# A change to a kernel

A Trainium2 kernel in raw Bass for eight cores. Each change is traced through the code before it is run; then its result is given, and at the end why.

## The inputs

From the reference program:

~~~python
kernel_name = 'mk_sandwich_d1_jaxref_2048_9138f5'
~~~

The reference program's inputs, by name, type and shape, before any split over the cores:

~~~text
L0_attn_hidden_states: float32 [4, 2048, 2048]
L0_attn_wq_a: float32 [2048, 64]
L0_attn_q_a_norm_w: float32 [64]
L0_attn_wq_b: float32 [64, 2048]
L0_attn_wkv_a: float32 [2048, 128]
L0_attn_kv_a_norm_w: float32 [64]
L0_attn_wkv_b: float32 [64, 2048]
L0_attn_wo: float32 [1024, 2048]
L0_ffn_W: float32 [2048, 2048]
L0_ffn_b: float32 [2048]
L0_ffn_lora_A: float32 [8, 16, 2048]
L0_ffn_lora_B: float32 [8, 2048, 16]
L0_ffn_gate_w: float32 [8, 2048]
L0_ffn_gate_b: float32 [8]
~~~

## The kernel

This version passes the check below. Parts that the changes do not touch are left out, as marked.

~~~python
import contextlib
import math
import numpy as np
import concourse.bass as bass
import concourse.mybir as mybir
from concourse.bass_utils import run_bass_kernel_spmd
F32 = mybir.dt.float32
BF16 = mybir.dt.bfloat16
AF = mybir.ActivationFunctionType
ALU = mybir.AluOpType
AX = mybir.AxisListType
D = 2048
SEQ = 2048
NB = 4
NH = 16
RT_F = 16
RT_O = 8
NQ = 1024
NE = 6
LAG = 3
SCALE = 128.0 ** -0.5
EPS_LN = 1e-5
EPS_RMS = 1e-6
ACT_PRJ = [9 * (rt + 1) if rt < RT_O else 9 * RT_O + 5 * (rt - RT_O + 1) for rt in range(RT_F)]
def _yarn_cos_sin(seq_len=SEQ, dim=64):
    ROPE_BASE, FACTOR = 10000.0, 40.0
    BETA_FAST, BETA_SLOW = 32.0, 1.0
    ORIG_MAX, MSCALE = 4096, 0.707
    def mscale(scale, m=1.0):
        if scale <= 1:
            return 1.0
        return 0.1 * m * math.log(scale) + 1.0
# ... lines 33 to 35 left out
    def corr_dim(num_rot):
        return dim * math.log(ORIG_MAX / (num_rot * 2 * math.pi)) / (2 * math.log(ROPE_BASE))
# ... lines 38 to 52 left out
_PERM = np.arange(64).reshape(32, 2).T.reshape(64).copy()
_PERM_ROT = _PERM[(np.arange(64) + 32) % 64].copy()
class Ev:
    def __init__(self, st, nc, name):
        self.sem = st.enter_context(nc.semaphore(name))
        self.n = 0
    def after(self, inst):
        inst.then_inc(self.sem, 1)
        self.n += 1
        return self.n
def build_full():
    nc = bass.Bass("TRN2", target_bir_lowering=False)
    def din(name, shape):
        return nc.dram_tensor(name, shape, F32, kind="ExternalInput").ap()
# ... lines 67 to 77 left out
    bcat_d = din("bcat", [128, D])
    brow_d = din("brow", [1, D])
    gateb_d = din("gateb", [128, 8])
    cosk_d = din("cosk", [64, SEQ])
    sink_d = din("sink", [64, SEQ])
    ident_d = din("ident", [128, 128])
    ones_d = din("ones1", [1, 128])
    out_d = nc.dram_tensor("out", [NQ, D], F32, kind="ExternalOutput").ap()
    xmid_d = nc.dram_tensor("xmid", [NQ, D], F32, kind="Internal").ap()
    with contextlib.ExitStack() as ST:
        E = ST.enter_context
        def sem(name):
            return E(nc.semaphore(name))
        def sb(st, name, shape, dt=BF16):
            return st.enter_context(nc.sbuf_tensor(name, shape, dt))
        ident_b = sb(ST, "ident_b", [128, 128])
        ones_b = sb(ST, "ones_b", [1, 128])
        ones_f = sb(ST, "ones_f", [65, 1], F32)
        brow_b = sb(ST, "brow_b", [1, D])
        gateb_b = sb(ST, "gateb_b", [128, 8], F32)
        qnw_b = sb(ST, "qnw_b", [64, 1], F32)
        kvnw_b = sb(ST, "kvnw_b", [64, 1], F32)
        eps_b = sb(ST, "eps_b", [128, 1], F32)
        eps_r = sb(ST, "eps_r", [128, 1], F32)
        st6b = [sb(ST, f"st6b{i}", [128, 24], F32) for i in range(2)]
        mvb = [sb(ST, f"mvb{i}", [128, 2], F32) for i in range(2)]
        rstdb = [sb(ST, f"rstdb{i}", [128, 1], F32) for i in range(2)]
        Wt_sb = [sb(ST, f"Wt{t}", [128, D]) for t in range(8)]
        wo_b = sb(ST, "wo_b", [128, 8 * D])
        woL = [sb(ST, f"woL{p}", [128, NQ]) for p in range(8)]
        ST12 = contextlib.ExitStack()
        cT = sb(ST12, "cT", [128, SEQ])
        rqT = sb(ST12, "rqT", [64, NQ])
        Vsb = [sb(ST12, f"V{rt}", [128, 1040]) for rt in range(RT_F)]
        cosk_b = sb(ST12, "cosk_b", [64, SEQ])
        sink_b = sb(ST12, "sink_b", [64, SEQ])
        wqnt_b = sb(ST12, "wqnt_b", [64, NH * 64])
        wknt_b = sb(ST12, "wknt_b", [64, NH * 64])
        wqbaug_b = sb(ST12, "wqbaug_b", [64, NH * 192])
        ST1 = contextlib.ExitStack()
        wqkva_b = sb(ST1, "wqkva_b", [128, RT_F * 192])
        wkvbv_b = sb(ST1, "wkvbv_b", [64, NH * 64])
        xtmp = [sb(ST1, f"xtmp{i}", [128, D], F32) for i in range(3)]
        lnb = [sb(ST1, f"lnb{i}", [128, D]) for i in range(2)]
        slab = [sb(ST1, f"slab{i}", [128, D]) for i in range(2)]
        prj = [sb(ST1, f"prj{i}", [128, 192]) for i in range(2)]
        sqs = [sb(ST1, f"sqs{i}", [128, 64], F32) for i in range(2)]
        st6 = [sb(ST1, f"st6{i}", [128, 24], F32) for i in range(2)]
        mv = [sb(ST1, f"mv{i}", [128, 2], F32) for i in range(2)]
        rstd = [sb(ST1, f"rstd{i}", [128, 1], F32) for i in range(6)]
        nbias = [sb(ST1, f"nbias{i}", [128, 1], F32) for i in range(2)]
        kpF = sb(ST1, "kpF", [64, SEQ])
        krx = sb(ST1, "krx", [64, SEQ])
        psP = ST1.enter_context(nc.psum_tensor("psP", [128, 1024], F32))
        psC = ST1.enter_context(nc.psum_tensor("psC", [128, 512], F32))
        psQ = ST1.enter_context(nc.psum_tensor("psQ", [128, 512], F32))
        psV = [ST1.enter_context(nc.psum_tensor(f"psV{i}", [128, 1024], F32)) for i in range(2)]
        ST1.close()
        ST2 = contextlib.ExitStack()
        QX = [sb(ST2, f"QX{i}", [128, NQ]) for i in range(2)]
        eS = [sb(ST2, f"eS{i}", [128, NQ]) for i in range(NE)]
        O_s = sb(ST2, "O_s", [65, NQ], F32)
        recT_b = sb(ST2, "recT_b", [128, 8])
        u_s = sb(ST2, "u_s", [64, 512], F32)
        t_s = sb(ST2, "t_s", [64, 512], F32)
        psS = [ST2.enter_context(nc.psum_tensor(f"psS{i}", [128, 1024], F32)) for i in range(2)]
        psO = [ST2.enter_context(nc.psum_tensor(f"psO{i}", [128, 512], F32)) for i in range(3)]
        psPr = ST2.enter_context(nc.psum_tensor("psPr", [128, 512], F32))
        ST2.close()
        ST12.close()
        xre = [sb(ST, f"xre{i}", [128, D], F32) for i in range(2)]
        lnT2 = [sb(ST, f"lnT2_{q}", [128, D]) for q in range(RT_O)]
        xaT = sb(ST, "xaT", [128, RT_O * 128])
        agw_b = sb(ST, "agw_b", [128, RT_F * 136])
        st6c = [sb(ST, f"st6c{i}", [128, 24], F32) for i in range(2)]
        mvc = [sb(ST, f"mvc{i}", [128, 2], F32) for i in range(2)]
        rstdc = [sb(ST, f"rstdc{i}", [128, 1], F32) for i in range(2)]
        nbc = [sb(ST, f"nbc{i}", [128, 1], F32) for i in range(2)]
        lg = sb(ST, "lg", [128, 8], F32)
        m1 = sb(ST, "m1", [128, 1], F32)
# ... lines 158 to 174 left out
        psW = [STw.enter_context(nc.psum_tensor(f"psW{i}", [128, 2048], F32)) for i in range(2)]
        STw.close()
        STt = contextlib.ExitStack()
        psT2 = [STt.enter_context(nc.psum_tensor(f"psT2{i}", [128, 1024], F32)) for i in range(2)]
        psA2 = [STt.enter_context(nc.psum_tensor(f"psA2_{i}", [128, 512], F32)) for i in range(2)]
        psXT = STt.enter_context(nc.psum_tensor("psXT", [128, 512], F32))
        STt.close()
        psF = [ST.enter_context(nc.psum_tensor(f"psF{i}", [128, 2048], F32)) for i in range(2)]
        d_small, d_rope, d_wq = sem("d_small"), sem("d_rope"), sem("d_wq")
        d_wqk, d_wkvbv, d_ident = sem("d_wqk"), sem("d_wkvbv"), sem("d_ident")
        d_rows, d_wqkva = sem("d_rows"), sem("d_wqkva")
        d_x = [sem(f"d_x{i}") for i in range(3)]
        d_wo, d_agw, d_bcat = sem("d_wo"), sem("d_agw"), sem("d_bcat")
        d_wt = [sem(f"d_wt{t}") for t in range(RT_F)]
        d_xre = [sem(f"d_xre{i}") for i in range(2)]
        d_xmid = [sem(f"d_xmid{i}") for i in range(2)]
        d_xr2 = [sem(f"d_xr2{i}") for i in range(2)]
        d_out = [sem(f"d_out{i}") for i in range(2)]
        p_eps, p_V1 = sem("p_eps"), sem("p_V1")
        v_wq, v_stat, v_nb, v_slab = sem("v_wq"), sem("v_stat"), sem("v_nb"), sem("v_slab")
        a_lnrs, a_rstd, a_ln, a_slab = sem("a_lnrs"), sem("a_rstd"), sem("a_ln"), sem("a_slab")
        t_T, t_C, t_P, t_V = sem("t_T"), sem("t_C"), sem("t_P"), sem("t_V")
        v_ct, a_V, v_rope = sem("v_ct"), sem("a_V"), sem("v_rope")
        t_wqk, v_wqk, p_one = sem("t_wqk"), sem("v_wqk"), sem("p_one")
        t_S, t_O, t_Qa, t_Qb = sem("t_S"), sem("t_O"), sem("t_Qa"), sem("t_Qb")
        t_den, t_BC, a_exp = sem("t_den"), sem("t_BC"), sem("a_exp")
        v_qa, v_qx, v_oev, v_rec, v_wol = sem("v_qa"), sem("v_qx"), sem("v_oev"), sem("v_rec"), sem("v_wol")
        t_W, v_mvb, a_rb, v_res, v_mvc, a_rc = sem("t_W"), sem("v_mvb"), sem("a_rb"), sem("v_res"), sem("v_mvc"), sem("a_rc")
        v_nbc, a_ln2 = sem("v_nbc"), sem("a_ln2")
        t_T2, a_ev, v_ev, t_A = sem("t_T2"), sem("a_ev"), sem("v_ev"), sem("t_A")
        v_e2, a_e2, v_xaw, t_XT, v_xaT = sem("v_e2"), sem("a_e2"), sem("v_xaw"), sem("t_XT"), sem("v_xaT")
        t_F, v_mvf, a_rf, v_out = sem("t_F"), sem("v_mvf"), sem("a_rf"), sem("v_out")
        vs = Ev(ST, nc, "v_self")
        as_ = Ev(ST, nc, "a_self")
        blk = E(nc.Block())
        @blk.sync
        def _sync(sp):
            for dst, src in ((qnw_b, qnw_d), (kvnw_b, kvnw_d), (gateb_b, gateb_d)):
                sp.dma_start(out=dst[:, :], in_=src[:, :]).then_inc(d_small, 16)
            for rt in range(RT_F):
                if rt >= 3:
# ... lines 216 to 221 left out
                    sp.wait_ge(d_xmid[q % 2], 16 * (q // 2))
                    sp.wait_ge(a_ln2, q - 1)
                sp.dma_start(out=xre[q % 2][:, :],
                             in_=x_full[q * 128:(q + 1) * 128, :]).then_inc(d_xre[q % 2], 16)
            for q in range(RT_O):
                sp.wait_ge(d_xmid[q % 2], 16 * (q // 2 + 1))
                if q < 2:
                    sp.wait_ge(d_xmid[q % 2], 16 * (RT_O // 2))
                    sp.wait_ge(a_ln2, RT_O)
                else:
                    sp.wait_ge(d_out[q % 2], 16 * (q // 2))
                sp.dma_start(out=xre[q % 2][:, :],
                             in_=xmid_d[q * 128:(q + 1) * 128, :]).then_inc(d_xr2[q % 2], 16)
        @blk.gpsimd
        def _pool(pl):
            pl.dma_start(out=cosk_b[:, :], in_=cosk_d[:, :]).then_inc(d_rope, 16)
            pl.dma_start(out=sink_b[:, :], in_=sink_d[:, :]).then_inc(d_rope, 16)
            pl.dma_start(out=wqbaug_b[:, :].rearrange("p (h c) -> p h c", c=192)[:, :, 64:192],
                         in_=wqbaug_d.rearrange("p (h c) -> p h c", c=128)).then_inc(d_wq, 16)
            pl.dma_start(out=wqnt_b[:, :], in_=wqnt_d[:, :]).then_inc(d_wqk, 16)
            pl.dma_start(out=wknt_b[:, :], in_=wknt_d[:, :]).then_inc(d_wqk, 16)
            pl.dma_start(out=wkvbv_b[:, :], in_=wkvbv_d[:, :]).then_inc(d_wkvbv, 16)
            pl.memset(eps_b[:, :], EPS_LN).then_inc(p_eps, 1)
            pl.memset(eps_r[:, :], EPS_RMS).then_inc(p_eps, 1)
            pl.memset(ones_f[:, :], 1.0).then_inc(p_one, 1)
            pl.dma_start(out=ident_b[:, :], in_=ident_d[:, :]).then_inc(d_ident, 16)
            pl.dma_start(out=ones_b[:, :], in_=ones_d[:, :]).then_inc(d_rows, 16)
            pl.dma_start(out=brow_b[:, :], in_=brow_d[:, :]).then_inc(d_rows, 16)
            pl.dma_start(out=wqkva_b[:, :].rearrange("p (t c) -> p t c", c=192),
                         in_=wqkva_d.rearrange("(t p) c -> p t c", p=128)).then_inc(d_wqkva, 16)
            for rt in range(RT_F):
                pl.memset(Vsb[rt][:, :], 1.0).then_inc(p_V1, 1)
            pl.wait_ge(v_rope, 1)
            pl.dma_start(out=wo_b[:, :].rearrange("p (t c) -> p t c", c=D),
                         in_=wo_d.rearrange("(t p) c -> p t c", p=128)).then_inc(d_wo, 16)
            for t in range(8):
                pl.dma_start(out=Wt_sb[t][:, :],
                             in_=wt_d[t * 128:(t + 1) * 128, :]).then_inc(d_wt[t], 16)
            pl.wait_ge(v_wol, 2 * NH)
            for t in range(8, RT_F):
                pl.dma_start(out=Wt_sb[t][:, :],
                             in_=wt_d[t * 128:(t + 1) * 128, :]).then_inc(d_wt[t], 16)
            pl.dma_start(out=agw_b[:, :].rearrange("p (t c) -> p t c", c=136),
                         in_=agw_d.rearrange("(t p) c -> p t c", p=128)).then_inc(d_agw, 16)
            for q in range(RT_O):
                pl.wait_ge(v_res, q + 1)
                pl.dma_start(out=xmid_d[q * 128:(q + 1) * 128, :],
                             in_=xre[q % 2][:, :]).then_inc(d_xmid[q % 2], 16)
            pl.wait_ge(t_T2, 4 * RT_O)
            pl.dma_start(out=bcat_b[:, :], in_=bcat_d[:, :]).then_inc(d_bcat, 16)
            for q in range(RT_O):
                pl.wait_ge(v_out, q + 1)
                pl.dma_start(out=out_d[q * 128:(q + 1) * 128, :],
                             in_=xre[q % 2][:, :]).then_inc(d_out[q % 2], 16)
            pl.wait_ge(d_out[0], 16 * (RT_O // 2))
            pl.wait_ge(d_out[1], 16 * (RT_O // 2))
        @blk.tensor
        def _tensor(te):
            def transposes(rt):
                i2 = rt % 2
                te.wait_ge(a_ln, rt + 1)
                for bi in range(4):
                    half = bi % 2
                    if half == 0 and 2 * rt + bi // 2 >= 1:
                        te.wait_ge(a_slab, 2 * rt + bi // 2)
                    if half == 1 and 2 * rt + bi // 2 >= 1:
                        te.wait_ge(v_slab, 2 * rt + bi // 2)
                    for t in range(4):
                        tt = bi * 4 + t
                        mm = te.matmul(psP[:, half * 512 + t * 128:half * 512 + (t + 1) * 128],
                                       lnb[i2][:, tt * 128:(tt + 1) * 128], ident_b[:, :],
                                       start=True, stop=True)
                    mm.then_inc(t_T, 1)
            def project(rt):
# ... lines 296 to 298 left out
                for g in range(4):
# ... lines 300 to 303 left out
                    for t in range(g * 4, (g + 1) * 4):
                        mm = te.matmul(psC[:, 0:192], slab[i2][:, t * 128:(t + 1) * 128],
                                       wqkva_b[:, t * 192:(t + 1) * 192], start=(t == 0),
                                       stop=(t == RT_F - 1), skip_group_check=True)
                mm.then_inc(t_C, 1)
            def flip(rt):
                i2 = rt % 2
                te.wait_ge(as_.sem, ACT_PRJ[rt])
                if rt >= 1:
                    te.wait_ge(v_ct, rt)
                mm = te.matmul(psQ[:, 0:128], prj[i2][:, 0:128], ident_b[:, :], start=True, stop=True)
                if rt < RT_O:
                    mm = te.matmul(psQ[0:64, 128:256], prj[i2][:, 128:192], ident_b[:, :],
                                   start=True, stop=True)
                mm.then_inc(t_P, 1)
            def values(rt):
                pv = psV[rt % 2]
                te.wait_ge(v_ct, rt + 1)
                if rt >= 2:
                    te.wait_ge(a_V, rt - 1)
                te.matmul(pv[:, 0:512], cT[0:64, rt * 128:(rt + 1) * 128], wkvbv_b[:, 0:512],
                          start=True, stop=True)
                te.matmul(pv[:, 512:1024], cT[0:64, rt * 128:(rt + 1) * 128], wkvbv_b[:, 512:1024],
                          start=True, stop=True).then_inc(t_V, 1)
            def merge_qk():
                te.wait_ge(d_wqk, 32)
                for h in range(NH):
                    mm = te.matmul(psV[0][0:64, h * 64:(h + 1) * 64], wqnt_b[:, h * 64:(h + 1) * 64],
                                   wknt_b[:, h * 64:(h + 1) * 64], start=True, stop=True)
                mm.then_inc(t_wqk, 1)
            te.wait_ge(d_ident, 16)
            for rt in range(RT_F):
# ... lines 336 to 344 left out
                if rt == 3:
                    te.wait_ge(d_wkvbv, 16)
                    te.wait_ge(v_wqk, 1)
                if rt >= 3:
                    values(rt - 3)
            project(RT_F - 1)
            flip(RT_F - 2)
            values(RT_F - 3)
            flip(RT_F - 1)
            values(RT_F - 2)
            values(RT_F - 1)
            def query_a(h, c):
                mm = te.matmul(psPr[:, :], wqbaug_b[:, h * 192:h * 192 + 128],
                               rqT[:, c * 512:(c + 1) * 512], start=True, stop=True)
                if c == 1:
                    mm._wait_ge(v_qx, 2 * h + 1)
                elif h == 1:
                    mm._wait_ge(v_qx, 2)
                elif h >= 3:
                    mm._wait_ge(v_wol, 2 * (h - 2))
                elif h == 2:
                    mm._wait_ge(v_qx, 4)
                mm.then_inc(t_Qa, 1)
            def query_b(h, c):
                te.matmul(psPr[0:64, :], wqbaug_b[:, h * 192 + 128:h * 192 + 192],
                          rqT[:, c * 512:(c + 1) * 512], start=True,
                          stop=True).then_inc(t_Qb, 1)._wait_ge(v_qa, 2 * h + c + 1)
            def den_flip(h):
                te.wait_ge(v_oev, 2 * h + 2)
                if h + 2 < NH:
                    te.wait_ge(v_qx, 2 * (h + 2) + 2)
                else:
                    te.wait_ge(v_wol, 2 * h)
                for c in range(8):
                    mm = te.matmul(psPr[:, c:c + 1], O_s[64:65, c * 128:(c + 1) * 128],
                                   ones_f[64:65, 0:1], start=True, stop=True)
                mm.then_inc(t_den, 1)
            def rec_spread(h, half):
                if half == 0:
                    te.wait_ge(v_rec, h + 1)
                else:
                    te.wait_ge(v_wol, 2 * h + 1)
                for c in range(4):
                    mm = te.matmul(psPr[0:64, c * 128:(c + 1) * 128],
                                   bass.AP(recT_b, 4 * half + c, [[8, 128], [0, 64]]),
                                   ident_b[:, :], start=True, stop=True)
                mm.then_inc(t_BC, 1)
            def scores(g):
                h, kt = divmod(g, RT_F)
                if kt == 0:
                    te.wait_ge(v_qx, 2 * h + 2)
                for c in range(2):
                    mm = te.matmul(psS[g % 2][:, c * 512:(c + 1) * 512],
                                   cT[:, kt * 128:(kt + 1) * 128],
                                   QX[h % 2][:, c * 512:(c + 1) * 512], start=True, stop=True)
                    if c == 0 and g >= 2:
                        mm._wait_ge(a_exp, g - 1)
                mm.then_inc(t_S, 1)
            def attend(g):
                h, kt = divmod(g, RT_F)
                for c in range(2):
                    i = 2 * h + c
                    mm = te.matmul(psO[i % 3][0:65, :], Vsb[kt][:, h * 65:(h + 1) * 65],
                                   eS[g % NE][:, c * 512:(c + 1) * 512], start=(kt == 0),
                                   stop=(kt == RT_F - 1), skip_group_check=True)
                    if kt == 0 and i >= 3:
                        mm._wait_ge(v_oev, i - 2)
                    if kt == RT_F - 1:
                        mm.then_inc(t_O, 1)
            te.wait_ge(v_wq, 1)
            te.wait_ge(p_one, 1)
            te.wait_ge(d_rows, 32)
            te.wait_ge(v_rope, 1)
            te.wait_ge(a_V, RT_F)
            query_a(0, 0)
            query_b(0, 0)
            query_a(0, 1)
            query_b(0, 1)
            for g in range(NH * RT_F):
                h, kt = divmod(g, RT_F)
                scores(g)
                if g >= LAG:
                    attend(g - LAG)
                if h + 1 < NH:
                    if kt == 0:
                        query_a(h + 1, 0)
                    if kt == 2:
                        query_b(h + 1, 0)
# ... lines 433 to 451 left out
            for q in range(RT_O):
                if q >= 2:
                    te.wait_ge(v_res, q - 1)
                for p in range(8):
                    for c in range(4):
                        mm = te.matmul(psW[q % 2][:, c * 512:(c + 1) * 512],
                                       woL[p][:, q * 128:(q + 1) * 128],
                                       wo_b[:, p * D + c * 512:p * D + (c + 1) * 512],
                                       start=(p == 0), stop=(p == 7), skip_group_check=True)
                mm.then_inc(t_W, 1)
            def flip2(q, bi):
# ... lines 463 to 468 left out
                for t in range(4):
                    tt = bi * 4 + t
                    half = bi // 2
                    mm = te.matmul(psT2[bi % 2][:, half * 512 + t * 128:half * 512 + (t + 1) * 128],
                                   ln2b[q][:, tt * 128:(tt + 1) * 128], ident_b[:, :],
                                   start=True, stop=True)
                mm.then_inc(t_T2, 1)
            def gate(q):
                if q >= 2:
                    te.wait_ge(v_xaw, q - 1)
                for g in range(4):
# ... lines 480 to 483 left out
                    for t in range(g * 4, (g + 1) * 4):
                        mm = te.matmul(psA2[q % 2][:, 0:136], lnT2[q][:, t * 128:(t + 1) * 128],
                                       agw_b[:, t * 136:(t + 1) * 136], start=(t == 0),
                                       stop=(t == RT_F - 1), skip_group_check=True)
                mm.then_inc(t_A, 1)
            def flip_xa(q):
                te.wait_ge(v_xaw, q + 1)
                if q >= 1:
                    te.wait_ge(v_xaT, q)
                te.matmul(psXT[:, 0:128], xaw[q % 2][:, :], ident_b[:, :], start=True,
                          stop=True).then_inc(t_XT, 1)
            te.wait_ge(v_res, RT_O - 1)
            te.wait_ge(a_ln2, RT_O - 1)
# ... lines 497 to 513 left out
            for q in range(RT_O):
                if q >= 2:
                    te.wait_ge(v_out, q - 1)
                for t in range(RT_F):
                    if q == 0:
                        te.wait_ge(d_wt[t], 16)
                    for c in range(4):
                        te.matmul(psF[q % 2][:, c * 512:(c + 1) * 512],
                                  lnT2[q][:, t * 128:(t + 1) * 128],
                                  Wt_sb[t][:, c * 512:(c + 1) * 512], start=(t == 0), stop=False,
                                  skip_group_check=True)
                if q == 0:
                    te.wait_ge(d_bcat, 16)
                for c in range(4):
                    te.matmul(psF[q % 2][:, c * 512:(c + 1) * 512], xaT[:, q * 128:(q + 1) * 128],
                              bcat_b[:, c * 512:(c + 1) * 512], start=False, stop=False,
                              skip_group_check=True)
                for c in range(4):
                    mm = te.matmul(psF[q % 2][:, c * 512:(c + 1) * 512], ones_b[0:1, :],
                                   brow_b[0:1, c * 512:(c + 1) * 512], start=False, stop=True,
                                   skip_group_check=True)
                mm.then_inc(t_F, 1)
        @blk.scalar
        def _scalar(ac):
# ... lines 538 to 550 left out
            def slab_out(rt, bi):
                i2 = rt % 2
                ac.wait_ge(t_T, 4 * rt + bi + 1)
                if rt >= 2:
                    ac.wait_ge(t_C, rt - 1)
                ac.activation(slab[i2][:, bi * 512:(bi + 1) * 512],
                              psP[:, 0:512], AF.Identity).then_inc(a_slab, 1)
            def rms(dst, col, src, i2):
                n = as_.after(ac.activation(sqs[i2][:, :], src, AF.Square,
                                            accum_out=rstd[col][:, 0:1]))
                ac.wait_ge(as_.sem, n)
                n = as_.after(ac.activation(rstd[col][:, :], rstd[col][:, :], AF.Ln,
                                            scale=1.0 / 64.0, bias=eps_r[:, 0:1]))
                ac.wait_ge(as_.sem, n)
                n = as_.after(ac.activation(rstd[col][:, :], rstd[col][:, :], AF.Exp, scale=-0.5))
                ac.wait_ge(as_.sem, n)
                return as_.after(ac.activation(dst, src, AF.Identity, scale=rstd[col][:, 0:1]))
            def norms(rt):
                i2 = rt % 2
                ac.wait_ge(t_C, rt + 1)
                if rt >= 2:
                    ac.wait_ge(t_P, rt - 1)
                rms(prj[i2][:, 0:64], 2 + i2, psC[:, 0:64], i2)
                n = as_.after(ac.activation(prj[i2][:, 64:128], psC[:, 64:128], AF.Identity))
                if rt < RT_O:
                    n = rms(prj[i2][:, 128:192], 4 + i2, psC[:, 128:192], i2)
                assert n == ACT_PRJ[rt]
            def values_out(rt):
                ac.wait_ge(t_V, rt + 1)
                ac.activation(Vsb[rt][:, :].rearrange("p (h c) -> p h c", c=65)[:, :, 0:64],
                              psV[rt % 2][:, 0:1024].rearrange("p (h c) -> p h c", c=64),
                              AF.Identity).then_inc(a_V, 1)
# ... lines 583 to 602 left out
            for q in range(RT_O):
                qb = q % 2
                ac.wait_ge(v_mvb, q + 1)
                n = as_.after(ac.activation(rstdb[qb][:, :], mvb[qb][:, 1:2], AF.Ln,
                                            bias=eps_b[:, 0:1]))
                ac.wait_ge(as_.sem, n)
                ac.activation(rstdb[qb][:, :], rstdb[qb][:, :], AF.Exp, scale=-0.5).then_inc(a_rb, 1)
                ac.wait_ge(v_mvc, q + 1)
                n = as_.after(ac.activation(rstdc[qb][:, :], mvc[qb][:, 1:2], AF.Ln,
                                            bias=eps_b[:, 0:1]))
                ac.wait_ge(as_.sem, n)
# ... lines 614 to 617 left out
            def flip2_out(q, bi):
                ac.wait_ge(t_T2, 4 * q + bi + 1)
                half = bi // 2
                ac.activation(lnT2[q][:, bi * 512:(bi + 1) * 512],
                              psT2[0][:, half * 512:(half + 1) * 512], AF.Identity).then_inc(a_ev, 1)
            def gate_exp(q):
                ac.wait_ge(v_e2, q + 1)
                ac.activation(e2s[:, :], e2s[:, :], AF.Exp).then_inc(a_e2, 1)
            for q in range(RT_O):
                flip2_out(q, 0)
                flip2_out(q, 2)
                if q >= 1:
                    gate_exp(q - 1)
            gate_exp(RT_O - 1)
            for q in range(RT_O):
                qb = q % 2
                ac.wait_ge(v_mvf, q + 1)
                n = as_.after(ac.activation(rstdb[qb][:, :], mvb[qb][:, 1:2], AF.Ln,
                                            bias=eps_b[:, 0:1]))
                ac.wait_ge(as_.sem, n)
                ac.activation(rstdb[qb][:, :], rstdb[qb][:, :], AF.Exp, scale=-0.5).then_inc(a_rf, 1)
        @blk.vector
        def _vector(ve):
            ve.wait_ge(d_wq, 16)
            ve.wait_ge(d_small, 48)
            wq3 = wqbaug_b[:, :].rearrange("p (h c) -> p h c", c=192)
            ve.tensor_scalar(wq3[:, :, 64:192], wq3[:, :, 64:192], qnw_b[:, 0:1], None,
                             ALU.mult).then_inc(v_wq, 1)
            def ln_stats(rt):
                i2 = rt % 2
                ve.wait_ge(d_x[rt % 3], 16 * (rt // 3 + 1))
                for i in range(4):
                    n = vs.after(ve.bn_stats(st6[i2][:, i * 6:(i + 1) * 6],
                                             xtmp[rt % 3][:, i * 512:(i + 1) * 512]))
                ve.wait_ge(vs.sem, n)
                if rt >= 2:
                    ve.wait_ge(a_lnrs, rt - 1)
                ve.bn_aggr(mv[i2][:, :], st6[i2][:, :]).then_inc(v_stat, 1)
            def ln_bias(rt):
                i2 = rt % 2
                ve.wait_ge(a_rstd, rt + 1)
                if rt >= 2:
                    ve.wait_ge(a_ln, rt - 1)
                ve.scalar_tensor_tensor(nbias[i2][:, :], mv[i2][:, 0:1], -1.0, rstd[i2][:, :],
                                        ALU.mult, ALU.mult).then_inc(v_nb, 1)
            def slab_out(rt, bi):
                i2 = rt % 2
                ve.wait_ge(t_T, 4 * rt + bi + 1)
                if rt >= 2:
                    ve.wait_ge(t_C, rt - 1)
                ve.tensor_copy(slab[i2][:, bi * 512:(bi + 1) * 512],
                               psP[:, 512:1024]).then_inc(v_slab, 1)
            def latents(rt):
                ve.wait_ge(t_P, rt + 1)
                cols = slice(rt * 128, (rt + 1) * 128)
                if rt < RT_O:
                    ve.tensor_copy(rqT[:, cols], psQ[0:64, 128:256])
                ve.tensor_copy(kpF[:, cols], psQ[64:128, 0:128])
                ve.tensor_scalar(cT[0:64, cols], psQ[0:64, 0:128], kvnw_b[:, 0:1], None,
                                 ALU.mult).then_inc(v_ct, 1)
            ln_stats(0)
            ln_bias(0)
            for rt in range(RT_F):
                if rt + 1 < RT_F:
                    ln_stats(rt + 1)
                if rt == 2:
                    ve.wait_ge(t_wqk, 1)
                    ve.tensor_scalar(wq3[:, :, 0:64],
                                     psV[0][0:64, :].rearrange("p (h c) -> p h c", c=64),
                                     qnw_b[:, 0:1], None, ALU.mult).then_inc(v_wqk, 1)
                slab_out(rt, 1)
                slab_out(rt, 3)
                if rt + 1 < RT_F:
                    ln_bias(rt + 1)
# ... lines 692 to 697 left out
            ve.tensor_copy(krx[0:32, :], kpF[32:64, :])
            n = vs.after(ve.tensor_copy(krx[32:64, :], kpF[0:32, :]))
            ve.wait_ge(vs.sem, n)
            ve.tensor_tensor(krx[:, :], krx[:, :], sink_b[:, :], ALU.mult)
            n = vs.after(ve.tensor_tensor(kpF[:, :], kpF[:, :], cosk_b[:, :], ALU.mult))
            ve.wait_ge(vs.sem, n)
            ve.wait_ge(t_V, RT_F)
            ve.tensor_tensor(cT[64:128, :], kpF[:, :], krx[:, :], ALU.add).then_inc(v_rope, 1)
            def query_a(h, c):
                cols = slice(c * 512, (c + 1) * 512)
                ve.wait_ge(t_Qa, 2 * h + c + 1)
                if h >= 2 and c == 0:
                    ve.wait_ge(t_S, (h - 1) * RT_F)
                ve.tensor_copy(QX[h % 2][0:64, cols], psPr[0:64, :])
                ve.tensor_tensor(u_s[:, :], psPr[64:128, :], cosk_b[:, cols],
                                 ALU.mult).then_inc(v_qa, 1)
            def query_b(h, c):
                cols = slice(c * 512, (c + 1) * 512)
                ve.wait_ge(t_Qb, 2 * h + c + 1)
                n = vs.after(ve.tensor_tensor(t_s[:, :], psPr[0:64, :], sink_b[:, cols], ALU.mult))
                ve.wait_ge(vs.sem, n)
                ve.tensor_tensor(QX[h % 2][64:128, cols], u_s[:, :], t_s[:, :],
                                 ALU.add).then_inc(v_qx, 1)
            def heads_evict(h, c):
                i = 2 * h + c
                ve.wait_ge(t_O, i + 1)
                if h >= 1:
                    ve.wait_ge(v_wol, 2 * (h - 1) + c + 1)
                ve.tensor_copy(O_s[:, c * 512:(c + 1) * 512],
                               psO[i % 3][0:65, :]).then_inc(v_oev, 1)
            def inverse(h):
                ve.wait_ge(t_den, h + 1)
                with nc.allow_low_precision(reason="1/denom stored bf16 for the broadcast matmul"):
                    ve.reciprocal(recT_b[:, :], psPr[:, 0:8]).then_inc(v_rec, 1)
            def heads_out(h, c):
                p, ph = h // 2, h % 2
                cols = slice(c * 512, (c + 1) * 512)
                ve.wait_ge(v_oev, 2 * h + 2)
                ve.wait_ge(t_BC, 2 * h + c + 1)
                ve.tensor_tensor(woL[p][ph * 64:(ph + 1) * 64, cols], O_s[0:64, cols],
                                 psPr[0:64, :], ALU.mult).then_inc(v_wol, 1)
            query_a(0, 0)
            query_b(0, 0)
            query_a(0, 1)
            query_b(0, 1)
            for h in range(NH):
                if h + 1 < NH:
                    query_a(h + 1, 0)
                if h > 0:
                    heads_evict(h - 1, 0)
                    heads_evict(h - 1, 1)
                if h + 1 < NH:
                    query_b(h + 1, 0)
                    query_a(h + 1, 1)
                    query_b(h + 1, 1)
                if h > 0:
                    inverse(h - 1)
                    heads_out(h - 1, 0)
                    heads_out(h - 1, 1)
            heads_evict(NH - 1, 0)
            heads_evict(NH - 1, 1)
            inverse(NH - 1)
            heads_out(NH - 1, 0)
            heads_out(NH - 1, 1)
            for q in range(RT_O):
                qb = q % 2
                ve.wait_ge(t_W, q + 1)
                for i in range(4):
                    n = vs.after(ve.bn_stats(st6b[qb][:, i * 6:(i + 1) * 6],
                                             psW[qb][:, i * 512:(i + 1) * 512]))
                ve.wait_ge(vs.sem, n)
                ve.bn_aggr(mvb[qb][:, :], st6b[qb][:, :]).then_inc(v_mvb, 1)
                ve.wait_ge(v_mvb, q + 1)
                ve.wait_ge(a_rb, q + 1)
                n = vs.after(ve.tensor_scalar(psW[qb][:, :], psW[qb][:, :], mvb[qb][:, 0:1],
                                              rstdb[qb][:, 0:1], ALU.subtract, op1=ALU.mult))
                ve.wait_ge(vs.sem, n)
                ve.wait_ge(d_xre[qb], 16 * (q // 2 + 1))
                ve.tensor_tensor(xre[qb][:, :], xre[qb][:, :], psW[qb][:, :],
                                 ALU.add).then_inc(v_res, 1)
                ve.wait_ge(v_res, q + 1)
                for i in range(4):
                    n = vs.after(ve.bn_stats(st6c[qb][:, i * 6:(i + 1) * 6],
                                             xre[qb][:, i * 512:(i + 1) * 512]))
                ve.wait_ge(vs.sem, n)
# ... lines 783 to 786 left out
            def flip2_out(q, bi):
                ve.wait_ge(t_T2, 4 * q + bi + 1)
                half = bi // 2
                ve.tensor_copy(lnT2[q][:, bi * 512:(bi + 1) * 512],
                               psT2[1][:, half * 512:(half + 1) * 512]).then_inc(v_ev, 1)
            def gate_a(q):
                ve.wait_ge(t_A, q + 1)
                n = vs.after(ve.tensor_tensor(lg[:, :], psA2[q % 2][:, 128:136], gateb_b[:, :],
                                              ALU.add))
                ve.wait_ge(vs.sem, n)
            def gate_m1(q):
                n = vs.after(ve.reduce_max(m1[:, :], lg[:, :], axis=AX.X))
                ve.wait_ge(vs.sem, n)
            def gate_l2(q):
                n = vs.after(ve.tensor_scalar(msk1[:, :], lg[:, :], m1[:, 0:1], None, ALU.is_ge))
                ve.wait_ge(vs.sem, n)
                n = vs.after(ve.scalar_tensor_tensor(l2t[:, :], msk1[:, :], -1e9, lg[:, :], ALU.mult,
                                                     ALU.add))
                ve.wait_ge(vs.sem, n)
            def gate_w(q):
                n = vs.after(ve.reduce_max(m2[:, :], l2t[:, :], axis=AX.X))
                ve.wait_ge(vs.sem, n)
                ve.tensor_scalar(msk2[:, :], l2t[:, :], m2[:, 0:1], None, ALU.is_ge)
                ve.tensor_tensor(e2s[:, :], m2[:, :], m1[:, :], ALU.subtract).then_inc(v_e2, 1)
                ve.wait_ge(a_e2, q + 1)
                n = vs.after(ve.tensor_scalar(g1[:, :], e2s[:, :], 1.0, None, ALU.add))
                ve.wait_ge(vs.sem, n)
                n = vs.after(ve.reciprocal(g1[:, :], g1[:, :]))
                ve.wait_ge(vs.sem, n)
                ve.tensor_tensor(g2[:, :], e2s[:, :], g1[:, :], ALU.mult)
                n = vs.after(ve.tensor_scalar(w8[:, :], msk1[:, :], g1[:, 0:1], None, ALU.mult))
                ve.wait_ge(vs.sem, n)
                n = vs.after(ve.scalar_tensor_tensor(w8[:, :], msk2[:, :], g2[:, 0:1], w8[:, :],
                                                     ALU.mult, ALU.add))
                ve.wait_ge(vs.sem, n)
                n = vs.after(ve.tensor_copy(w128[:, :].rearrange("p (a b) -> p a b", a=8),
                                            bass.AP(w8, 0, [[8, 128], [1, 8], [0, 16]])))
                ve.wait_ge(vs.sem, n)
                if q >= 2:
# ... lines 826 to 828 left out
            def xa_out(q):
                ve.wait_ge(t_XT, q + 1)
                ve.tensor_copy(xaT[:, q * 128:(q + 1) * 128], psXT[:, 0:128]).then_inc(v_xaT, 1)
# ... lines 832 to 850 left out
            for q in range(RT_O):
                qb = q % 2
                ve.wait_ge(t_F, q + 1)
                for i in range(4):
                    n = vs.after(ve.bn_stats(st6b[qb][:, i * 6:(i + 1) * 6],
                                             psF[qb][:, i * 512:(i + 1) * 512]))
                ve.wait_ge(vs.sem, n)
                ve.bn_aggr(mvb[qb][:, :], st6b[qb][:, :]).then_inc(v_mvf, 1)
                ve.wait_ge(v_mvf, q + 1)
                ve.wait_ge(a_rf, q + 1)
                n = vs.after(ve.tensor_scalar(psF[qb][:, :], psF[qb][:, :], mvb[qb][:, 0:1],
                                              rstdb[qb][:, 0:1], ALU.subtract, op1=ALU.mult))
                ve.wait_ge(vs.sem, n)
                ve.wait_ge(d_xr2[qb], 16 * (q // 2 + 1))
# ... lines 865 to 867 left out
def make_in_maps(ins):
# ... lines 869 to 876 left out
    W = np.asarray(ins["L0_ffn_W"], dtype=np.float32)
# ... lines 878 to 911 left out
    for c in range(8):
        b, half = c // 2, c % 2
        order = np.arange(SEQ) if half == 0 else np.r_[NQ:SEQ, 0:NQ]
        m = dict(shared)
        m["x_full"] = np.ascontiguousarray(hs[b][order])
# ... lines 917 to 920 left out
def kernel(**ins):
    in_maps = make_in_maps(ins)
    nc = build_full()
    res = run_bass_kernel_spmd(nc, in_maps, core_ids=list(range(8)))
    out = np.empty((NB, SEQ, D), np.float32)
    for c in range(8):
        b, half = c // 2, c % 2
        out[b, half * NQ:(half + 1) * NQ, :] = np.asarray(res.results[c]["out"])
    return out
~~~

## The check

Each version is built for the chip and then run in the instruction-level simulator with its race detector on. The run must end, and the outputs must be finite and agree with the reference within bounds. A version can fail by a data race, a semaphore race, a deadlock, NaN or inf, wrong values, a read of memory that it has not written, or a refusal by the build. The simulator fills memory that was never written with NaN and refuses most reads of bytes that still belong to an earlier tile.

## Change 1, to the kernel above

~~~diff
--- before.py
+++ after.py
@@ -92,7 +92,7 @@
             return st.enter_context(nc.sbuf_tensor(name, shape, dt))
         ident_b = sb(ST, "ident_b", [128, 128])
         ones_b = sb(ST, "ones_b", [1, 128])
-        ones_f = sb(ST, "ones_f", [65, 1], F32)
+        ones_f = sb(ST, "ones_f", [128, 1])
         brow_b = sb(ST, "brow_b", [1, D])
         gateb_b = sb(ST, "gateb_b", [128, 8], F32)
         qnw_b = sb(ST, "qnw_b", [64, 1], F32)
@@ -107,13 +107,13 @@
         woL = [sb(ST, f"woL{p}", [128, NQ]) for p in range(8)]
         ST12 = contextlib.ExitStack()
         cT = sb(ST12, "cT", [128, SEQ])
-        rqT = sb(ST12, "rqT", [64, NQ])
+        rqT = sb(ST12, "rqT", [128, NQ])
         Vsb = [sb(ST12, f"V{rt}", [128, 1040]) for rt in range(RT_F)]
         cosk_b = sb(ST12, "cosk_b", [64, SEQ])
         sink_b = sb(ST12, "sink_b", [64, SEQ])
         wqnt_b = sb(ST12, "wqnt_b", [64, NH * 64])
         wknt_b = sb(ST12, "wknt_b", [64, NH * 64])
-        wqbaug_b = sb(ST12, "wqbaug_b", [64, NH * 192])
+        wqbaug_b = sb(ST12, "wqbaug_b", [128, NH * 192 + 64])
         ST1 = contextlib.ExitStack()
         wqkva_b = sb(ST1, "wqkva_b", [128, RT_F * 192])
         wkvbv_b = sb(ST1, "wkvbv_b", [64, NH * 64])
@@ -137,6 +137,7 @@
         QX = [sb(ST2, f"QX{i}", [128, NQ]) for i in range(2)]
         eS = [sb(ST2, f"eS{i}", [128, NQ]) for i in range(NE)]
         O_s = sb(ST2, "O_s", [65, NQ], F32)
+        den_b = sb(ST2, "den_b", [128, NQ])
         recT_b = sb(ST2, "recT_b", [128, 8])
         u_s = sb(ST2, "u_s", [64, 512], F32)
         t_s = sb(ST2, "t_s", [64, 512], F32)
@@ -195,7 +196,8 @@
         a_lnrs, a_rstd, a_ln, a_slab = sem("a_lnrs"), sem("a_rstd"), sem("a_ln"), sem("a_slab")
         t_T, t_C, t_P, t_V = sem("t_T"), sem("t_C"), sem("t_P"), sem("t_V")
         v_ct, a_V, v_rope = sem("v_ct"), sem("a_V"), sem("v_rope")
-        t_wqk, v_wqk, p_one = sem("t_wqk"), sem("v_wqk"), sem("p_one")
+        t_wqk, v_wqk, p_one, v_den = sem("t_wqk"), sem("v_wqk"), sem("p_one"), sem("v_den")
+        v_den0 = sem("v_den0")
         t_S, t_O, t_Qa, t_Qb = sem("t_S"), sem("t_O"), sem("t_Qa"), sem("t_Qb")
         t_den, t_BC, a_exp = sem("t_den"), sem("t_BC"), sem("a_exp")
         v_qa, v_qx, v_oev, v_rec, v_wol = sem("v_qa"), sem("v_qx"), sem("v_oev"), sem("v_rec"), sem("v_wol")
@@ -236,7 +238,7 @@
         def _pool(pl):
             pl.dma_start(out=cosk_b[:, :], in_=cosk_d[:, :]).then_inc(d_rope, 16)
             pl.dma_start(out=sink_b[:, :], in_=sink_d[:, :]).then_inc(d_rope, 16)
-            pl.dma_start(out=wqbaug_b[:, :].rearrange("p (h c) -> p h c", c=192)[:, :, 64:192],
+            pl.dma_start(out=wqbaug_b[0:64, 0:NH * 192].rearrange("p (h c) -> p h c", c=192)[:, :, 64:192],
                          in_=wqbaug_d.rearrange("p (h c) -> p h c", c=128)).then_inc(d_wq, 16)
             pl.dma_start(out=wqnt_b[:, :], in_=wqnt_d[:, :]).then_inc(d_wqk, 16)
             pl.dma_start(out=wknt_b[:, :], in_=wknt_d[:, :]).then_inc(d_wqk, 16)
@@ -244,6 +246,13 @@
             pl.memset(eps_b[:, :], EPS_LN).then_inc(p_eps, 1)
             pl.memset(eps_r[:, :], EPS_RMS).then_inc(p_eps, 1)
             pl.memset(ones_f[:, :], 1.0).then_inc(p_one, 1)
+            pl.wait_ge(p_one, 1)
+            pl.memset(rqT[64:128, :], 0.0).then_inc(p_one, 1)
+            pl.wait_ge(p_one, 2)
+            pl.memset(wqbaug_b[64:128, :], 0.0).then_inc(p_one, 1)
+            pl.wait_ge(p_one, 3)
+            pl.memset(wqbaug_b[0:64, NH * 192:], 0.0).then_inc(p_one, 1)
+            pl.wait_ge(p_one, 4)
             pl.dma_start(out=ident_b[:, :], in_=ident_d[:, :]).then_inc(d_ident, 16)
             pl.dma_start(out=ones_b[:, :], in_=ones_d[:, :]).then_inc(d_rows, 16)
             pl.dma_start(out=brow_b[:, :], in_=brow_d[:, :]).then_inc(d_rows, 16)
@@ -366,18 +375,18 @@
                     mm._wait_ge(v_qx, 4)
                 mm.then_inc(t_Qa, 1)
             def query_b(h, c):
-                te.matmul(psPr[0:64, :], wqbaug_b[:, h * 192 + 128:h * 192 + 192],
+                te.matmul(psPr[:, :], wqbaug_b[:, h * 192 + 128:h * 192 + 256],
                           rqT[:, c * 512:(c + 1) * 512], start=True,
                           stop=True).then_inc(t_Qb, 1)._wait_ge(v_qa, 2 * h + c + 1)
             def den_flip(h):
-                te.wait_ge(v_oev, 2 * h + 2)
+                te.wait_ge(v_den, 2 * h + 2)
                 if h + 2 < NH:
                     te.wait_ge(v_qx, 2 * (h + 2) + 2)
                 else:
                     te.wait_ge(v_wol, 2 * h)
                 for c in range(8):
-                    mm = te.matmul(psPr[:, c:c + 1], O_s[64:65, c * 128:(c + 1) * 128],
-                                   ones_f[64:65, 0:1], start=True, stop=True)
+                    mm = te.matmul(psPr[:, c:c + 1], den_b[:, c * 128:(c + 1) * 128],
+                                   ones_f[:, 0:1], start=True, stop=True)
                 mm.then_inc(t_den, 1)
             def rec_spread(h, half):
                 if half == 0:
@@ -385,8 +394,8 @@
                 else:
                     te.wait_ge(v_wol, 2 * h + 1)
                 for c in range(4):
-                    mm = te.matmul(psPr[0:64, c * 128:(c + 1) * 128],
-                                   bass.AP(recT_b, 4 * half + c, [[8, 128], [0, 64]]),
+                    mm = te.matmul(psPr[:, c * 128:(c + 1) * 128],
+                                   bass.AP(recT_b, 4 * half + c, [[8, 128], [0, 128]]),
                                    ident_b[:, :], start=True, stop=True)
                 mm.then_inc(t_BC, 1)
             def scores(g):
@@ -412,7 +421,7 @@
                     if kt == RT_F - 1:
                         mm.then_inc(t_O, 1)
             te.wait_ge(v_wq, 1)
-            te.wait_ge(p_one, 1)
+            te.wait_ge(p_one, 4)
             te.wait_ge(d_rows, 32)
             te.wait_ge(v_rope, 1)
             te.wait_ge(a_V, RT_F)
@@ -640,7 +649,7 @@
         def _vector(ve):
             ve.wait_ge(d_wq, 16)
             ve.wait_ge(d_small, 48)
-            wq3 = wqbaug_b[:, :].rearrange("p (h c) -> p h c", c=192)
+            wq3 = wqbaug_b[0:64, 0:NH * 192].rearrange("p (h c) -> p h c", c=192)
             ve.tensor_scalar(wq3[:, :, 64:192], wq3[:, :, 64:192], qnw_b[:, 0:1], None,
                              ALU.mult).then_inc(v_wq, 1)
             def ln_stats(rt):
@@ -671,7 +680,7 @@
                 ve.wait_ge(t_P, rt + 1)
                 cols = slice(rt * 128, (rt + 1) * 128)
                 if rt < RT_O:
-                    ve.tensor_copy(rqT[:, cols], psQ[0:64, 128:256])
+                    ve.tensor_copy(rqT[0:64, cols], psQ[0:64, 128:256])
                 ve.tensor_copy(kpF[:, cols], psQ[64:128, 0:128])
                 ve.tensor_scalar(cT[0:64, cols], psQ[0:64, 0:128], kvnw_b[:, 0:1], None,
                                  ALU.mult).then_inc(v_ct, 1)
@@ -725,6 +734,15 @@
                     ve.wait_ge(v_wol, 2 * (h - 1) + c + 1)
                 ve.tensor_copy(O_s[:, c * 512:(c + 1) * 512],
                                psO[i % 3][0:65, :]).then_inc(v_oev, 1)
+            def den_split(h, c):
+                cols = slice(c * 512, (c + 1) * 512)
+                ve.wait_ge(v_oev, 2 * h + c + 1)
+                if h >= 1:
+                    ve.wait_ge(t_den, h)
+                n = vs.after(ve.tensor_copy(den_b[0:1, cols], O_s[64:65, cols]))
+                ve.wait_ge(vs.sem, n)
+                ve.tensor_tensor(den_b[32:33, cols], O_s[64:65, cols], den_b[0:1, cols],
+                                 ALU.subtract).then_inc(v_den, 1)
             def inverse(h):
                 ve.wait_ge(t_den, h + 1)
                 with nc.allow_low_precision(reason="1/denom stored bf16 for the broadcast matmul"):
@@ -736,10 +754,12 @@
                 ve.wait_ge(t_BC, 2 * h + c + 1)
                 ve.tensor_tensor(woL[p][ph * 64:(ph + 1) * 64, cols], O_s[0:64, cols],
                                  psPr[0:64, :], ALU.mult).then_inc(v_wol, 1)
+            ve.memset(den_b[:, :], 0.0).then_inc(v_den0, 1)
             query_a(0, 0)
             query_b(0, 0)
             query_a(0, 1)
             query_b(0, 1)
+            ve.wait_ge(v_den0, 1)
             for h in range(NH):
                 if h + 1 < NH:
                     query_a(h + 1, 0)
@@ -751,11 +771,15 @@
                     query_a(h + 1, 1)
                     query_b(h + 1, 1)
                 if h > 0:
+                    den_split(h - 1, 0)
+                    den_split(h - 1, 1)
                     inverse(h - 1)
                     heads_out(h - 1, 0)
                     heads_out(h - 1, 1)
             heads_evict(NH - 1, 0)
             heads_evict(NH - 1, 1)
+            den_split(NH - 1, 0)
+            den_split(NH - 1, 1)
             inverse(NH - 1)
             heads_out(NH - 1, 0)
             heads_out(NH - 1, 1)
~~~

### Trace

1. Hunks in order.
 - `ones_f`: from [65,1] F32 to [128,1] bf16.
 - `rqT`: 64 to 128 partitions. `wqbaug_b`: [64,3072] to [128,3136].
 - New `den_b` [128,1024] bf16 in `ST2`, between `O_s` and `recT_b`.
 - New semaphores `v_den` and `v_den0`.
 - The `wqbaug_b` DMA is limited to `[0:64, 0:NH*192]`.
 - Pool gains three memsets on `p_one`, counts 2 to 4.
 - `query_b` writes all 128 rows of `psPr`. `den_flip` waits `v_den` and contracts 128 rows of `den_b`. `rec_spread` emits 128 rows.
 - The PE's wait on `p_one` goes from 1 to 4. `wq3` and the `rqT` copy are limited to rows 0:64.
 - New `den_split`, a `den_b` memset, a `v_den0` wait and the calls.

2. `ones_f`. Pool writes 1.0 over all 128 rows, and the PE waits `p_one` 4. In `den_flip` both operands are bf16, 128 rows each, and the output is `psPr[:, c:c+1]`, fp32. The old `O_s[64:65]` by `ones_f[64:65]` reads are gone, and no printed line still indexes the old shape.

3. Pool memsets. `rqT[64:128]` is disjoint from DVE's `rqT[0:64, cols]`. `wqbaug_b[64:128]` and `wqbaug_b[0:64, 3072:]` are disjoint from the DMA and from `wq3`, which stop at row 63 and column 3071. Could different increments meet one `p_one` wait? Each memset follows a wait for the previous count, so 1, 2, 3, 4 come one at a time; the PE's 4 covers them all.

4. Reads of the widened `wqbaug_b`. `query_b(0,·)` takes columns 128..255, of which 192..255 belong to head 1's merged part. That part is written by the DVE `tensor_scalar` that increments `v_wqk`, which the PE waits on at rt 3. For h=7 the columns are 1472..1599; 1536..1599 belong to head 8, same writer. For h=15 they are 3008..3135, and 3072..3135 is the zeroed tail, inside width 3136. Rows 64..127 are zero in both operands, so no NaN enters the product and rows 0:64 keep their value.

5. `psPr` rows 64:128 under `query_b`. Could they be overwritten while DVE reads `psPr[64:128, :]` for `u_s`? That `tensor_tensor` itself carries `v_qa`, and `query_b` has `._wait_ge(v_qa, 2 * h + c + 1)`. The next `query_a` waits `v_qx` or `v_wol`. Ordered.

6. `rec_spread` now fills all four quadrants of the bank. Half 0 waits `v_rec`, set by the reciprocal that reads `psPr[:, 0:8]`. Half 1 waits `v_wol` 2h+1, set after `heads_out(h,0)` has read rows 0:64. The stationary AP has 128 rows with step 8 and a zero step of 128: legal, and rows 0:64 hold the same reciprocals.

7. Where `den_b` lies. Offsets from the base shared by `ST1` and `ST2`: `QX` 0..4095, `eS` 4096..16383, `O_s` 16384..20479, `den_b` 20480..22527. In `ST1`: `wqkva_b` to 6143, `wkvbv_b` to 8191, `xtmp0` to 16383, `xtmp1` 16384..24575. So the memset lands on `xtmp1`, last used for row tile 13. Is ACT perhaps still reading it? DVE passed `ve.wait_ge(t_V, RT_F)` before the memset. `values(15)` on the PE follows `transposes(15)`, which waits `a_ln` 16, counted by ACT after its layer-norm passes (the body of `ln_apply` is left out). Its load was awaited through `d_x[1]` by DVE. The shifted `u_s` and `t_s` fall on `xtmp1` and `xtmp2`, under the same chain.

8. Space. `ST2` stays far smaller than `ST1`: about 26.6 KB against more than 56 KB. The lasting growth is 128 bytes from `wqbaug_b`. Later-phase tensors over `den_b` come after its last read: `den_flip(15)` leads through `t_den` to `inverse(15)` and `v_wol` 32. Pool waits that before `agw_b`; `t_W` follows `den_flip` on the PE. The unseen part of `_sync` is not guessed at.

9. `den_b` initialisation. The memset increments `v_den0`, DVE waits it before the loop, and `den_split` comes later; `v_den` carries that order to the PE. Rows other than 0 and 32 are zero, so the 128-row contraction reads nothing unwritten.

10. `den_split` by trip. h=0: no `t_den` wait; `v_oev` 1 and 2 hold; `v_den` reaches 2, which is what `den_flip(0)` waits. h=7: waits `t_den` 7, so `den_flip(6)` has finished reading `den_b`; `v_den` becomes 16 = 2·7+2. h=15: `t_den` 15, `v_den` 32. The residual reads row 0 after a `vs` wait. `O_s` row 64 is overwritten by `heads_evict(h+1,c)` only after `v_wol`, which follows `inverse(h)`, `t_den`, `den_flip(h)` and `v_den` 2h+2. The dropped `v_oev` wait is implied by `v_den`.

11. Deadlock. `den_flip(h)` also waits `v_qx` 2(h+2)+2. DVE performs `query_b(h+2,1)` before `den_split(h,·)` in trip h+1... The loop queries head h'+1 in trip h' and splits head h'-1; with h'=h+1 those are heads h+2 and h, as needed. In trip 15 no queries remain; `den_flip(14)` waits `v_wol` 28, already reached after head 13. The order among unseen PE lines is unchanged by the diff; no cycle appears.

12. Operand legality of the subtraction. `O_s[64:65]` and `den_b[0:1]` are both in SBUF, starting in quadrants 2 and 0. The Trainium skill on VectorE says that such an instruction can hang together with a later one, and that the compiler back end refuses differing start partitions. Is a hang reachable? The second input reads quadrant 0. After c=0, the next `tensor_copy` reads first from quadrant 2 and writes quadrant 0, whereas the last output began in quadrant 1; it is therefore held until the subtraction ends. Its own 2-port read would also be quadrant 2. After c=1, `inverse` waits `t_den`, which depends on `v_den` from the subtraction. So the hang clause is not met. Whether this build applies the back end's refusal is not shown: the kernel sets `target_bir_lowering=False`, and the raw language lists the case as a hazard rather than as an error. This stays a residual risk.

13. Numbers. Row 0 holds the bf16 denominator, row 32 the bf16 remainder, and the fp32 sum in PSUM restores about 16 bits before a reciprocal that is stored as bf16 anyway. Start partitions 0, 32 and 64 are regular, and a bf16 output from `tensor_tensor` is already used for `QX`.

14. Weighing. No race, unwritten read, cycle or value error follows from the printed lines. The riskiest new access is the `den_b` memset over `xtmp1`, closed by `ve.wait_ge(t_V, RT_F)`; the riskiest form is the cross-quadrant subtraction, whose hang condition the held copy and the `t_den` wait close. The forecast is a pass, with a build refusal as the main alternative.

Verdict before the run: it passes the check (chance of passing: 69 in 100).

### Result

The version passed the check.

## Why change 1 passed

A near version failed with a data race:

~~~text
RaceCondition: Serialization hazard (Pool instruction with Q7 core 4 writing SBUF partitions 64-79 then Pool instruction with Q7 core 0 writing SBUF partitions 64-79): the earlier instruction is Pool instruction #13 and engine Pool is only synchronized with Pool instructions through #4 when the current instruction issues; two Q7 cores both reading, or both writing, the same 16 SBUF partitions at the same time can corrupt data and hang the Pool engine (seen on trn2 hardware). Make the Pool engine wait for the earlier instruction's completion before it issues the current one.
Earlier instruction:
[cut]
~~~

From that version to this one:

~~~diff
--- before.py
+++ after.py
@@ -247,7 +247,11 @@
             pl.memset(eps_r[:, :], EPS_RMS).then_inc(p_eps, 1)
             pl.memset(ones_f[:, :], 1.0).then_inc(p_one, 1)
+            pl.wait_ge(p_one, 1)
             pl.memset(rqT[64:128, :], 0.0).then_inc(p_one, 1)
+            pl.wait_ge(p_one, 2)
             pl.memset(wqbaug_b[64:128, :], 0.0).then_inc(p_one, 1)
+            pl.wait_ge(p_one, 3)
             pl.memset(wqbaug_b[0:64, NH * 192:], 0.0).then_inc(p_one, 1)
+            pl.wait_ge(p_one, 4)
             pl.dma_start(out=ident_b[:, :], in_=ident_d[:, :]).then_inc(d_ident, 16)
             pl.dma_start(out=ones_b[:, :], in_=ones_d[:, :]).then_inc(d_rows, 16)
~~~

The easiest break was on Pool. `pl.memset(ones_f[:, :], 1.0)` covers 128 partitions from 0, and `pl.memset(rqT[64:128, :], 0.0)` starts at 64. By the settled rule, the Q7 cores are counted from the operand's start partition. Partitions 64-79 therefore belong to core 4 in the first memset and to core 0 in the second. The Trainium skill on GPSIMD says a core may begin the next Pool instruction while others still work on the previous one.

The added `pl.wait_ge(p_one, 1)` holds the `rqT` memset until `ones_f` has completed. The near version lacks it, and its message names exactly this core pair: core 4, then core 0, both writing 64-79. The message cuts off the text of the earlier instruction, #13. The memsets of `eps_b` and `eps_r` also cover 128 partitions from 0, so it may be any of the three; the wait covers them all, because each core works through its Pool instructions in order. The rule on two cores writing the same 16 partitions comes from the message.

The way back is covered as well. The `Vsb` memsets start at partition 0 again, and `pl.wait_ge(p_one, 3)` stands before them, after the `wqbaug_b[64:128, :]` memset. Waits 2 and 4 part memsets whose cores do not collide. The unchanged kernel's printed Pool memsets all start at partition 0, so each core kept its own partitions.

The trace in hindsight. The forecast was right. Step 3 touched the deciding lines: its "Each memset follows a wait for the previous count" is true, but it tested only a semaphore race and never the Q7 core map, so the pass was reached without the risk that the near version's message shows. Step 14 ranked the `den_b` memset and the subtraction as riskiest instead. Step 8's "lasting" is loose: `wqbaug_b` lies in `ST12`, which is closed before `xre` is allocated. Step 12's doubt is settled for this checker only: the build accepted `O_s[64:65, cols]` with `den_b[0:1, cols]`. The skill page on VectorE says the compiler back end refuses differing SBUF start partitions (NCC_IBIR297); on a chip, not run. Step 7 rested partly on `ln_apply`, step 8 on `_sync`, and step 11 on left-out tensor-engine lines.

To carry over. When a change adds Pool memsets that start at a partition other than 0, list the Pool instructions before and after them, not only the adjacent ones, by start partition and check that a completion wait or an explicit drain separates any two in which different Q7 cores write the same 16 partitions.
